# A change to a kernel

A Trainium2 kernel in raw Bass. Each change is traced through the code before it is run; then its result is given, and at the end why.

## The inputs

From the reference program:

~~~python
kernel_name = 'mk_decoder_postln_d2_seqx_r4_4818c7'
~~~

The reference program's inputs, by name, type and shape:

~~~text
x: float32 [32, 128, 256]
ctx_1024: float32 [32, 128, 256]
L0_attn_Wg: float32 [256, 256]
L0_attn_bg: float32 [256]
L0_attn_Wv: float32 [256, 256]
L0_attn_bv: float32 [256]
L0_attn_Wo: float32 [256, 256]
L0_attn_bo: float32 [256]
L0_xattn_Wq: float32 [256, 256]
L0_xattn_bq: float32 [256]
L0_xattn_Wk: float32 [256, 256]
L0_xattn_bk: float32 [256]
L0_xattn_Wv: float32 [256, 256]
L0_xattn_bv: float32 [256]
L0_xattn_Wo: float32 [256, 256]
L0_xattn_bo: float32 [256]
L0_ffn_w_int8: int32 [256, 256]
L0_ffn_weight_scale: float32 []
L0_ffn_bias: float32 [256]
L1_attn_ln_w: float32 [256]
L1_attn_ln_b: float32 [256]
L1_attn_v_w: float32 [512, 256]
L1_attn_v_b: float32 [512]
L1_attn_mx_w: float32 [1152, 256]
L1_attn_mx_b: float32 [1152]
L1_attn_h_w: float32 [256, 512]
L1_attn_h_b: float32 [256]
L1_attn_qk_gamma: float32 [2, 128]
L1_attn_qk_beta: float32 [2, 128]
L1_attn_ema_delta: float32 [256, 16, 1]
L1_attn_ema_alpha: float32 [256, 16, 1]
L1_attn_ema_beta: float32 [256, 16, 1]
L1_attn_ema_gamma: float32 [256, 16]
L1_attn_ema_omega: float32 [256]
L1_attn_rb_alpha: float32 [1, 128]
L1_attn_rb_beta: float32 [1, 128]
L1_xattn_Wq: float32 [1024, 256]
L1_xattn_bq: float32 [1024]
L1_xattn_Wk: float32 [1024, 256]
L1_xattn_bk: float32 [1024]
L1_xattn_Wv: float32 [1024, 256]
L1_xattn_bv: float32 [1024]
L1_xattn_Wo: float32 [256, 1024]
L1_xattn_bo: float32 [256]
L1_ffn_router_w: float32 [8, 256]
L1_ffn_w1: float32 [8, 256, 1024]
L1_ffn_w2: float32 [8, 1024, 256]
~~~

## The kernel

This version passes the check below. Parts that the changes do not touch are left out, as marked.

~~~python
import math
from contextlib import ExitStack
import numpy as np
import concourse.bass as bass
from concourse import mybir
F32 = mybir.dt.float32
BF16 = mybir.dt.bfloat16
I32 = mybir.dt.int32
U32 = mybir.dt.uint32
ALU = mybir.AluOpType
ACT = mybir.ActivationFunctionType
AX = mybir.AxisListType
P = 128
B, S, D = 32, 128, 256
# ... lines 15 to 176 left out
def l0_attn_heads(nc, x_in, gv, va, rn, lno, ln, ident, wo, bo, x_out):
    G = 4
    GUARD = -1e5
    with ExitStack() as stack:
# ... lines 181 to 183 left out
        after = kit.sb("after", [P, P])
# ... lines 185 to 192 left out
        cm = kit.sb("cm", [P, 2, 2, HALF, P])
        wt = kit.sb("wt", [P, 2, HALF, P])
        e = kit.sb("e", [P, 2, 2, HALF, P])
        on3 = kit.sb("on3", [P, 3, HD])
        rd = kit.sb("rd", [P, 2, 2, P])
        et = kit.sb("et", [P, 2, HALF, P])
        st = kit.sb("st", [P, 2, 5, 2, HALF])
        ot = kit.sb("ot", [P, 2, 2, P])
        x, xb = kit.sb("x", [P, 2, D]), kit.sb("xb", [P, 2, D])
        r = kit.sb("r", [P, 2, G, D])
        y = kit.sb("y", [P, G, D])
        stats = kit.sb("stats", [P, 2, 6])
        mv = kit.sb("mv", [P, 2, G, 2])
        lnm = kit.sb("lnm", [P, 2, 4, G])
        neg, half, eps = (kit.sb(n, [P, G]) for n in ("neg", "half", "eps"))
        ps_s = kit.ps("ps_s", [P, 4, 2, 2, P])
        ps_e = [kit.ps(f"ps_e{i}", [P, 4, P]) for i in range(2)]
        ps_a = [kit.ps(f"ps_a{u}", [P, 4, P]) for u in range(2)]
        names = ("w_loaded", "zeroed", "one_set", "set", "after_cut", "guard_set", "identb_set", "parted", "l_padded", "r_padded", "transposed", "ops_copied",
                 "scored", "tanh_done", "corr_done", "corr_masked", "rows_summed", "denom_done", "inv_done", "inv_summed",
                 "suminv_done", "fit_done", "weighted", "exped", "e_transposed", "et_copied",
                 "applied", "inverted", "divided", "multiplied", "x_biased", "residual_done", "stats_done", "mv_done", "ln_step", "ln_done", "normed")
        (w_loaded, zeroed, one_set, set_, after_cut, guard_set, identb_set, parted, l_padded, r_padded, transposed, ops_copied,
         scored, tanh_done, corr_done, corr_masked, rows_summed, denom_done, inv_done, inv_summed,
         suminv_done, fit_done, weighted, exped, e_transposed, et_copied,
         applied, inverted, divided, multiplied, x_biased, residual_done, stats_done, mv_done, ln_step, ln_done, normed) = (kit.sem(n) for n in names)
        x_loaded = [kit.sem(f"x_loaded{b}") for b in range(2)]
        stored = [kit.sem(f"stored{t}") for t in range(G)]
        def walk(steps):
            for s in range(-2, TILES + 8):
                for lag, g in steps:
                    if 0 <= s - lag < TILES:
                        g(s - lag)
        def flat(a):
            return a.rearrange("p u h -> p (u h)")
        def last_of_group(g):
            return lambda n: g(n // G) if n % G == G - 1 else None
        with nc.Block() as block:
            @block.gpsimd
            def _(pool):
                pool.memset(lpad[:, :, :, :], 0.0).then_inc(zeroed, 1)
                pool.memset(rpad[:, :, :, :], 0.0).then_inc(zeroed, 1)
                pool.memset(ones[:, :], 1.0).then_inc(set_, 1)
                pool.memset(on3[:, 0:3:2, :], 1.0).then_inc(parted, 1)
                pool.memset(on3[:, 1, :], 0.0).then_inc(parted, 1)
                pool.memset(after[:, :], 0.0).then_inc(zeroed, 1)
                pool.memset(half[:, :], -0.5).then_inc(set_, 1)
                pool.memset(neg[:, :], -1.0).then_inc(set_, 1)
                pool.memset(eps[:, :], LN_EPS).then_inc(set_, 1)
                pool.wait_ge(zeroed, 3)
                pool.affine_select(out=after[:, :], in_=after[:, :], compare_op=ALU.is_ge, fill=-1e30, base=0,
                                   pattern=[[-1, P]], channel_multiplier=1).then_inc(after_cut, 1)
                pool.memset(lpad[:, :, :, HD + 1:HD + 2], 1.0).then_inc(one_set, 1)
                pool.memset(rpad[:, :, :, HD:HD + 1], 1.0).then_inc(one_set, 1)
                pool.wait_ge(after_cut, 1)
                pool.wait_ge(one_set, 2)
                pool.wait_ge(set_, 4)
                def pads(n):
                    slot_free(pool, transposed, n, 2, 2)
                    pool.tensor_tensor(lpad[:, n % 2, :, 0:HD], gv[:, n, :].rearrange("p (h d) -> p h d", d=HD), spread(rn[:, n, :], HD), ALU.mult)
                    pool.tensor_copy(lpad[:, n % 2, :, HD:HD + 1], lno[:, n, :].unsqueeze(2)).then_inc(l_padded, 1)
                    pool.tensor_copy(rpad[:, n % 2, :, HD + 1:HD + 2], ln[:, n, :].unsqueeze(2)).then_inc(r_padded, 1)
                def mask_corr(n, u):
                    item_done(pool, corr_done, 2 * n + u)
                    slot_free(pool, weighted, 2 * n + u, 4)
                    pool.tensor_tensor(cm[:, n % 2, u, :, :], c[:, u, :, :], after[:, :].unsqueeze(1).to_broadcast([P, HALF, P]),
                                       ALU.add).then_inc(corr_masked, 1)
                def bias_x(n):
                    if n == 0:
                        pool.wait_ge(w_loaded, 32)
                    item_done(pool, x_loaded[n % 2], n // 2, 16)
                    slot_free(pool, residual_done, n, 2)
                    pool.tensor_tensor(xb[:, n % 2, :], x[:, n % 2, :], b_o[:, :], ALU.add).then_inc(x_biased, 1)
                def roots(g):
                    item_done(pool, mv_done, g, G)
                    slot_free(pool, normed, g, 2, G)
                    pool.tensor_tensor(lnm[:, g % 2, 2, :], mv[:, g % 2, :, 1], eps[:, :], ALU.add).then_inc(ln_step, 1)
                    pool.wait_ge(ln_step, 3 * g + 1)
                    pool.tensor_tensor(lnm[:, g % 2, 0, :], lnm[:, g % 2, 2, :], half[:, :], ALU.pow).then_inc(ln_step, 1)
                    pool.wait_ge(ln_step, 3 * g + 2)
# ... lines 273 to 280 stand in the diff
                sp.dma_start(b_o[:, :], bcast(bo)).then_inc(w_loaded, 16)
                def load(n):
                    slot_free(sp, x_biased, n, 2)
                    sp.dma_start(x[:, n % 2, :], x_in[n, :, :]).then_inc(x_loaded[n % 2], 16)
                def store(n):
                    item_done(sp, normed, n)
                    sp.dma_start(x_out[n, :, :], y[:, n % G, :]).then_inc(stored[n % G], 16)
                unrolled(TILES, [(0, load), (8, store)])
                for t in range(G):
                    sp.wait_ge(stored[t], 16 * TILES // G)
            @block.vector
            def _(dve):
                def small(i):
                    return ps_a[0][:, i, 0:H]
                def correlate(n, u):
                    i = 2 * n + u
                    item_done(dve, tanh_done, i)
                    slot_free(dve, corr_masked, i, 2)
                    slot_free(dve, rows_summed, n, 1)
                    dve.scalar_tensor_tensor(out=c[:, u, :, :].rearrange("p (r g) k -> p r g k", g=2),
                                             in0=f[:, u, :, :].rearrange("p (r g) k -> p r g k", g=2),
                                             scalar=1.0, in1=ps_s[:, :, :, 0, :], op0=ALU.add, op1=ALU.mult).then_inc(corr_done, 1)
                def weigh(n, u):
                    i = 2 * n + u
                    item_done(dve, fit_done, n)
                    item_done(dve, corr_masked, i)
                    slot_free(dve, exped, i, 2)
                    dve.tensor_tensor(wt[:, u, :, :], cm[:, n % 2, u, :, :], spread(small(3)[:, HALF * u:HALF * u + HALF], P), ALU.mult).then_inc(weighted, 1)
                def row_sums(n):
                    item_done(dve, corr_done, 2 * n + 1)
                    dve.tensor_reduce(st[:, n % 2, 0, :, :], c[:, :, :, :], AX.X, ALU.add).then_inc(rows_summed, 1)
                    item_done(dve, rows_summed, n)
                    if n + 1 < TILES:
                        dve.wait_ge(ops_copied, 2 * (n + 1) + 1)
                    dve.tensor_scalar(small(1), flat(st[:, n % 2, 0, :, :]), 0.25 / S, 1.0, ALU.mult, ALU.add).then_inc(denom_done, 1)
                    item_done(dve, denom_done, n)
                    slot_free(dve, inv_summed, n, 2)
                    dve.reciprocal(flat(st[:, n % 2, 1, :, :]), small(1)).then_inc(inv_done, 1)
                def fitness(n):
                    item_done(dve, inv_summed, n)
                    dve.reciprocal(small(2), small(0)).then_inc(suminv_done, 1)
                    item_done(dve, suminv_done, n)
                    dve.scalar_tensor_tensor(out=small(3), in0=flat(st[:, n % 2, 1, :, :]), scalar=0.25, in1=small(2),
                                             op0=ALU.mult, op1=ALU.mult).then_inc(fit_done, 1)
                def divide(n):
                    item_done(dve, applied, n)
                    slot_free(dve, divided, n, 2)
                    dve.reciprocal(rd[:, n % 2, :, :], ps_e[0][:, 2:4, :]).then_inc(inverted, 1)
                    item_done(dve, inverted, n)
                    slot_free(dve, multiplied, n, 2)
                    dve.tensor_tensor(ot[:, n % 2, :, :], ps_e[0][:, 0:2, :], rd[:, n % 2, :, :], ALU.mult).then_inc(divided, 1)
                def residual(n):
                    g, t = n // G, n % G
                    item_done(dve, multiplied, n)
                    item_done(dve, x_biased, n)
                    slot_free(dve, normed, n, 2 * G)
                    dve.tensor_tensor(r[:, g % 2, t, :], ps_e[1][:, 0:2, :].rearrange("p a b -> p (a b)"), xb[:, n % 2, :],
                                      ALU.add).then_inc(residual_done, 1)
                    item_done(dve, residual_done, n)
                    slot_free(dve, mv_done, n, 2)
                    dve.bn_stats(stats[:, n % 2, :], r[:, g % 2, t, :]).then_inc(stats_done, 1)
# ... lines 342 to 348 stand in the diff
                pe.wait_ge(identb_set, 1)
                pe.wait_ge(guard_set, 1)
                pe.wait_ge(set_, 4)
                def transposes(n):
                    item_done(pe, l_padded, n)
                    item_done(pe, r_padded, n)
                    for u in range(2):
                        slot_free(pe, ops_copied, 2 * n + u, 2)
                        if u == 0:
                            slot_free(pe, weighted, n, 2, 2)
                        for g in range(2):
                            at = slice(HALF * u + 4 * g, HALF * u + 4 * g + 4)
                            pe.transpose(ps_a[u][:, g, :], lpad[:, n % 2, at, :].rearrange("p r d -> p (r d)"), ident[:, :])
                            last = pe.transpose(ps_a[u][:, 2 + g, :], rpad[:, n % 2, at, :].rearrange("p r d -> p (r d)"), ident[:, :])
                        last.then_inc(transposed, 1)
                def score(n, u):
                    i = 2 * n + u
                    item_done(pe, ops_copied, i)
                    slot_free(pe, corr_done, i, 1)
                    for g in range(2):
                        for q in range(4):
                            pe.matmul(ps_s[:, q, g, 0, :], ops[32 * q:32 * q + HD, n % 2, u, g, :],
                                      ops[32 * q:32 * q + HD, n % 2, u, g, :], start=True, stop=True)
                    for q in range(4):
                        pe.matmul(ps_s[:, q, :, 1, :], identb[:, :], guardb[:, :, :], start=True, stop=False)
                    for g in range(2):
                        for q in range(4):
                            last = pe.matmul(ps_s[:, q, g, 1, :], ops[32 * q:32 * q + 32, n % 2, u, g, :],
                                             ops[32 * q:32 * q + 32, n % 2, u, 2 + g, :], start=False, stop=g == 1)
                    last.then_inc(scored, 1)
                def sum_inverse(n):
                    item_done(pe, inv_done, n)
                    if n + 1 < TILES:
                        pe.wait_ge(ops_copied, 2 * (n + 1) + 1)
                    pe.matmul(ps_a[0][:, 0, 0:H], ones[:, :], flat(st[:, n % 2, 1, :, :]), start=True, stop=True).then_inc(inv_summed, 1)
                def transpose_e(n, j):
                    i = 4 * n + j
                    item_done(pe, exped, 2 * n + j // 2)
                    if j == 0:
                        slot_free(pe, divided, n, 1)
                    elif j == 1:
                        slot_free(pe, residual_done, n, 1)
                    else:
                        pe.wait_ge(et_copied, i - 1)
                    for h in range(4):
                        last = pe.transpose(ps_e[j % 2][:, h, :], e[:, n % 2, j // 2, 4 * (j % 2) + h, :], ident[:, :])
                    last.then_inc(e_transposed, 1)
                def apply(n):
                    if n == 0:
                        pe.wait_ge(parted, 2)
                    item_done(pe, et_copied, n, 4)
                    for u in range(2):
                        for odd in range(2):
                            for j in range(4):
                                g, q = j // 2, 2 * (j % 2) + odd
                                pe.matmul(ps_e[0][32 * j:32 * j + 32, u, :],
                                                 va[:, n, 4 * u + j, odd:odd + 2, :].rearrange("p a d -> p (a d)"),
                                                 et[:, u, 2 * q + g, :], start=odd == 0, stop=odd == 1)
                        for odd in range(2):
                            for j in range(4):
                                g, q = j // 2, 2 * (j % 2) + odd
                                last = pe.matmul(ps_e[0][32 * j:32 * j + 32, 2 + u, :], on3[:, odd:odd + 2, :].rearrange("p a d -> p (a d)"),
                                                 et[:, u, 2 * q + g, :], start=odd == 0, stop=odd == 1)
                    last.then_inc(applied, 1)
                def multiply(n):
                    if n == 0:
                        pe.wait_ge(w_loaded, 32)
                    item_done(pe, divided, n)
                    item_done(pe, et_copied, n, 4)
                    for k in range(2):
# ... lines 419 to 427 stand in the diff
                act.wait_ge(after_cut, 1)
                act.activation(guardb[:, :, :], after[:, :].unsqueeze(1).to_broadcast([P, 2, P]), ACT.Copy, scale=GUARD / -1e30).then_inc(guard_set, 1)
                def copy_ops(n):
                    for u in range(2):
                        i = 2 * n + u
                        item_done(act, transposed, i)
                        slot_free(act, scored, i, 4)
                        act.activation(ops[:, n % 2, u, :, :], ps_a[u][:, :, :], ACT.Copy).then_inc(ops_copied, 1)
                def guard(n, u):
                    i = 2 * n + u
                    item_done(act, scored, i)
                    slot_free(act, corr_done, i, 2)
                    act.activation(f[:, u, :, :].rearrange("p (r g) k -> p r g k", g=2), ps_s[:, :, :, 1, :], ACT.Tanh, scale=0.5).then_inc(tanh_done, 1)
                def exponentials(n, u):
                    i = 2 * n + u
                    item_done(act, weighted, i)
                    slot_free(act, e_transposed, i, 4, 2)
                    act.activation(e[:, n % 2, u, :, :], wt[:, u, :, :], ACT.Exp).then_inc(exped, 1)
                def copy_et(n):
                    slot_free(act, applied, n, 1)
                    for j in range(4):
                        item_done(act, e_transposed, 4 * n + j)
                        act.activation(et[:, j // 2, 4 * (j % 2):4 * (j % 2) + 4, :], ps_e[j % 2][:, :, :], ACT.Copy).then_inc(et_copied, 1)
                def normalise(n):
                    g, t = n // G, n % G
                    item_done(act, ln_done, g)
# ... lines 454 to 460 stand in the diff
        self.stats = kit.sb("ln_stats", [P, 2, 6])
        self.mv = kit.sb("ln_mv", [P, 2, 2])
        self.ve = kit.sb("ln_ve", [P, 2, 1])
        self.rstd = kit.sb("ln_rstd", [P, 2, 1])
        self.half = kit.sb("ln_half", [P, 1])
        self.spare = kit.sb("ln_spare", [P, 1])
        self.eps = kit.sb("ln_eps", [P, 1])
        self.half_set = kit.sem("ln_half_set")
        self.stats_done, self.mv_done = kit.sem("ln_stats_done"), kit.sem("ln_mv_done")
        self.ve_done, self.rstd_done = kit.sem("ln_ve_done"), kit.sem("ln_rstd_done")
    def preset(self, pool):
        pool.memset(self.half[:, :], -0.5).then_inc(self.half_set, 1)
        pool.memset(self.eps[:, :], LN_EPS).then_inc(self.half_set, 1)
        pool.wait_ge(self.half_set, 2)
    def statistics(self, dve, r, n, u, normed):
        dve.bn_stats(self.stats[:, u, :], r).then_inc(self.stats_done, 1)
        item_done(dve, self.stats_done, n)
        slot_free(dve, normed, n, 2)
        if type(n) is not int:
            dve.memset(self.spare[:, :], 0.0)
        dve.bn_aggr(self.mv[:, u, :], self.stats[:, u, :]).then_inc(self.mv_done, 1)
    def root(self, pool, n, u, normed):
        item_done(pool, self.mv_done, n)
        pool.tensor_tensor(self.ve[:, u, :], self.mv[:, u, 1:2], self.eps[:, :], ALU.add).then_inc(self.ve_done, 1)
        item_done(pool, self.ve_done, n)
        slot_free(pool, normed, n, 2)
        pool.tensor_tensor(self.rstd[:, u, :], self.ve[:, u, :], self.half[:, :], ALU.pow).then_inc(self.rstd_done, 1)
    def apply(self, dve, out, r, n, u, normed):
        item_done(dve, self.rstd_done, n)
        dve.tensor_scalar(out, r, self.mv[:, u, 0:1], self.rstd[:, u, :], ALU.subtract, ALU.mult).then_inc(normed, 1)
def attention_output(nc, name, att, w, bo, x_in, x_out):
    feats = att.shape[2]
    chunks = feats // P
    with ExitStack() as stack:
        kit = Kit(nc, stack, name)
        ident = kit.sb("ident", [P, P])
        wo = kit.sb("wo", [P, chunks, D])
        bias = kit.sb("bias", [P, D])
        a = kit.sb("a", [P, 2, feats])
        at = kit.sb("at", [P, 2, feats])
        x = kit.sb("x", [P, 2, D])
        xb = kit.sb("xb", [P, 2, D])
        r = kit.sb("r", [P, 2, D])
        y = kit.sb("y", [P, 2, D])
        ps_t = [kit.ps(f"ps_t{u}", [P, feats]) for u in range(2)]
        ps_y = [kit.ps(f"ps_y{u}", [P, D]) for u in range(2)]
        w_loaded, b_loaded, made = kit.sem("w_loaded"), kit.sem("b_loaded"), kit.sem("ident_made")
        a_loaded = [kit.sem(f"a_loaded{u}") for u in range(2)]
        x_loaded = [kit.sem(f"x_loaded{u}") for u in range(2)]
        stored = [kit.sem(f"stored{u}") for u in range(2)]
        transposed, at_copied, projected = kit.sem("transposed"), kit.sem("at_copied"), kit.sem("projected")
        x_biased, residual_done, normed = kit.sem("x_biased"), kit.sem("residual_done"), kit.sem("normed")
        norm = NormSteps(kit)
        with nc.Block() as block:
            @block.sync
            def _(sp):
                sp.dma_start(wo[:, :, :], w.rearrange("(k p) n -> p k n", p=P)).then_inc(w_loaded, 16)
                sp.dma_start(bias[:, :], bcast(bo)).then_inc(b_loaded, 16)
                def load(k, u):
                    n = 2 * k + u
                    slot_free(sp, transposed, n, 2)
                    sp.dma_start(a[:, u, :], att[n, :, :]).then_inc(a_loaded[u], 16)
                    slot_free(sp, x_biased, n, 2)
                    sp.dma_start(x[:, u, :], x_in[n, :, :]).then_inc(x_loaded[u], 16)
                pipeline(sp, TILES // 2, 2, [(0, load)])
            @block.tensor
            def _(pe):
                pe.wait_ge(made, 2)
                def transposes(k, u):
                    n = 2 * k + u
                    item_done(pe, a_loaded[u], k, 16)
                    slot_free(pe, at_copied, n, 2)
                    for c in range(chunks):
                        last = pe.transpose(ps_t[u][:, c * P:(c + 1) * P], a[:, u, c * P:(c + 1) * P], ident[:, :])
                    last.then_inc(transposed, 1)
                def project(k, u):
                    n = 2 * k + u
                    if type(n) is int and n == 0:
                        pe.wait_ge(w_loaded, 16)
                    item_done(pe, at_copied, n)
# ... lines 541 to 561 left out
            def _(pool):
# ... lines 563 to 565 left out
                def bias_x(k, u):
# ... lines 567 to 572 left out
                pipeline(pool, TILES // 2, 2, [(1, root), (0, bias_x)])
            @block.vector
            def _(dve):
                def residual(k, u):
# ... lines 577 to 583 left out
                def apply(k, u):
                    n = 2 * k + u
                    slot_free(dve, stored[u], k, 1, 16)
                    norm.apply(dve, y[:, u, :], r[:, u, :], n, u, normed)
                pipeline(dve, TILES // 2, 2, [(0, residual), (1, apply)])
        kit.clear_semaphores()
def l0_xattn(nc, x_in, ctx, wq, wk, wv, wo, bq, bk, bv, bo, parity, x_out):
    G = 4
    NG, GP, PAIRS = TILES // G, G * P, H // 2
    with ExitStack() as stack:
# ... lines 594 to 639 left out
        def walk(steps):
            for s in range(-G, TILES + 8):
                for lag, count, f in steps:
                    if 0 <= s - lag < count:
                        f(s - lag)
        def at_part(i, f):
            return (i - G, TILES, lambda n: f(n // G) if n % G == 0 else None)
        with nc.Block() as block:
            @block.gpsimd
            def _(pool):
# ... lines 650 to 662 left out
                def bias_x(g):
# ... lines 664 to 674 left out
                def roots(g):
# ... lines 676 to 684 left out
                walk([(1, TILES, scale_e), at_part(5, bias_x), (G + 3, TILES, lambda n: roots(n // G) if n % G == 0 else None)])
# ... lines 686 to 713 left out
            def _(pe):
# ... lines 715 to 751 left out
                def score(n):
                    g, t = n // G, n % G
                    if n == 0:
                        pe.wait_ge(band_ready, 1)
                        pe.wait_ge(made_b, 1)
                    item_done(pe, k_biased, g, 4)
                    for u in range(2):
                        slot_free(pe, shifted, 2 * n + u, 2)
                        for q in range(2):
                            pe.matmul(ps_s[u][:, q, :, :], identb[:, :], bandb[:, :, :], start=True, stop=False)
                        for c in range(2):
                            for q in range(2):
                                at = slice(32 * (2 * u + q), 32 * (2 * u + q) + 32)
                                last = pe.matmul(ps_s[u][:, q, 2 * c:2 * c + 2, :], qt[at, g % 2, c, t * P:(t + 1) * P],
                                                 kt[at, g % 2, c, :, t * P:(t + 1) * P], start=False, stop=c == 1)
                        last.then_inc(scored, 1)
                def transpose_e(n):
                    for j in range(4):
                        item_done(pe, e_scaled, 2 * n + j // 2)
                        if j == 0:
                            slot_free(pe, ot_copied, n, 1)
                        elif j == 1:
                            slot_free(pe, residual_done, n, 2)
                        else:
                            pe.wait_ge(et_copied, 4 * n + j - 1)
                        for i in range(4):
                            last = pe.transpose(ps_e[j % 2][:, i, :], en[:, n % 2, j // 2, 4 * (j % 2) + i, :], ident[:, :])
                        last.then_inc(e_transposed, 1)
                def apply(n):
# ... lines 781 to 789 left out
                def multiply(n):
# ... lines 791 to 799 left out
                walk([(0, TILES, score), (2, TILES, transpose_e), at_part(0, transposes), at_part(1, project_q), at_part(2, project_k),
                      at_part(3, project_v), (2, TILES, apply), (3, TILES, multiply)])
            @block.scalar
            def _(act):
# ... lines 804 to 825 left out
                def exponentials(n):
                    slot_free(act, e_scaled, n, 2, 2)
                    for u in range(2):
                        item_done(act, shifted, 2 * n + u)
                        act.activation(e[:, n % 2, u, :, :], sx[:, u, :, :], ACT.Exp, scale=HD ** -0.5).then_inc(exped, 1)
                def copy_et(n):
# ... lines 832 to 839 left out
                def normalise(n):
# ... lines 841 to 845 left out
                walk([(2, TILES, copy_et), at_part(0, copy_xct), at_part(1, bias_q), at_part(2, bias_k), (0, TILES, exponentials),
                      (2, TILES, copy_ot), (8, TILES, normalise)])
            @block.vector
            def _(dve):
# ... lines 850 to 878 left out
                def residual(n):
# ... lines 880 to 891 left out
                walk([(0, TILES, shift), (1, TILES, sums), at_part(3, bias_v), (3, TILES, residual)])
        kit.clear_semaphores()
def l0_ffn(nc, x_in, w_int, w_scale, bias_row, ln_w, ln_b, x_out, xn_out):
# ... lines 895 to 897 left out
    with ExitStack() as stack:
# ... lines 899 to 939 left out
        with nc.Block() as block:
# ... lines 941 to 971 left out
            def _(pool):
# ... lines 973 to 981 left out
                def bias_x(g):
# ... lines 983 to 990 left out
                def roots(g):
# ... lines 992 to 1014 left out
                for s in range(NG + 2):
                    if s < NG:
                        rms(s)
                        bias_x(s)
                    if 0 <= s - 1 < NG:
                        roots(s - 1)
# ... lines 1021 to 1023 left out
            def _(act):
# ... lines 1025 to 1036 left out
                def apply(g):
# ... lines 1038 to 1045 left out
                for s in range(1, NG + 2):
# ... lines 1047 to 1050 left out
                    if 0 <= s - 2 < NG:
                        apply(s - 2)
            @block.tensor
            def _(pe):
# ... lines 1055 to 1063 left out
                def multiply(g):
# ... lines 1065 to 1071 left out
                for s in range(NG):
                    transposes(s)
                    multiply(s)
            @block.vector
            def _(dve):
# ... lines 1077 to 1103 left out
                def residual(g):
# ... lines 1105 to 1130 left out
                for s in range(NG + 2):
                    if s < NG:
                        statistics(s)
                    if 0 <= s - 1 < NG:
                        residual(s - 1)
# ... lines 1136 to 1247 left out
def mega_attn(nc, x_in, xn_in, mx_in, m, x_out):
# ... lines 1249 to 1251 left out
    with ExitStack() as stack:
# ... lines 1253 to 1316 left out
        with nc.Block() as block:
# ... lines 1318 to 1370 left out
            def _(act):
# ... lines 1372 to 1399 left out
                def copy_et(g):
# ... lines 1401 to 1410 left out
                for g in range(NG + 1):
# ... lines 1412 to 1416 left out
                    if g < NG:
# ... lines 1418 to 1420 left out
                        copy_et(g)
# ... lines 1422 to 1424 left out
            def _(dve):
# ... lines 1426 to 1517 left out
                def apply(g):
# ... lines 1519 to 1523 left out
                for g in range(NG + 2):
# ... lines 1525 to 1528 left out
                    if 0 <= g - 2:
                        apply(g - 2)
# ... lines 1531 to 1540 left out
            def _(pe):
# ... lines 1542 to 1571 left out
                def score(g):
                    item_done(pe, qk_done, g)
                    slot_free(pe, et_copied, g, 1)
                    for t in range(G):
                        last = pe.matmul(ps_s[:, t, :], qt[:, t * P:(t + 1) * P], kt[:, t * P:(t + 1) * P], start=True, stop=True)
                    last.then_inc(scored, 1)
# ... lines 1578 to 1596 left out
                def transpose_e(g):
                    item_done(pe, e_scaled, g)
                    for t in range(G):
                        last = pe.transpose(ps_s[:, t, :], en[:, t, :], ident[:, :])
                    last.then_inc(e_transposed, 1)
# ... lines 1602 to 1633 left out
                for g in range(NG + 1):
                    if g < NG:
                        project_z(g)
                        project_v(g)
                        score(g)
# ... lines 1639 to 1649 left out
def l1_xattn(nc, x_in, ctx, w, att_out):
# ... lines 1651 to 1657 left out
    with ExitStack() as stack:
# ... lines 1659 to 1688 left out
        with nc.Block() as block:
# ... lines 1690 to 1711 left out
            def _(pe):
# ... lines 1713 to 1736 left out
                def score(n, t, b, j, s):
                    item_done(pe, qk_biased, n)
                    slot_free(pe, shifted, n, 1)
                    for c in range(2):
                        for r in range(2):
                            last = pe.matmul(ps_s[:, r, c, :], qkt[W * r:W * r + W, s, 0, c, :],
                                             qkt[W * r:W * r + W, s, 1, c, :], start=True, stop=True)
                    last.then_inc(scored, 1)
                def transpose_e(n, t, b, j, s):
                    item_done(pe, exped, n)
                    slot_free(pe, et_copied, n, 1)
                    for h in range(QH):
                        last = pe.transpose(ps_e[:, h, :], e[:, s, h, :], ident[:, :])
                    last.then_inc(e_transposed, 1)
                def apply(n, t, b, j, s):
# ... lines 1752 to 1759 left out
                pipeline(pe, rounds, 2 * UNITS, [(3, per_unit8(transpose_e)), (0, per_tile8(transposes)), (2, per_unit8(score)),
                                                 (1, per_unit8(project)), (3, per_unit8(apply))])
            @block.scalar
            def _(act):
# ... lines 1764 to 1768 left out
                def exponentials(n, t, b, j, s):
                    item_done(act, shifted, n)
                    slot_free(act, e_transposed, n, 2)
                    act.activation(e[:, s, :, :], sx[:, s, :, :], ACT.Exp, scale=W ** -0.5).then_inc(exped, 1)
                def copy_et(n, t, b, j, s):
# ... lines 1774 to 1776 left out
                pipeline(act, rounds, 2 * UNITS, [(3, per_unit8(copy_et)), (0, per_tile8(copy_xct)), (2, per_unit8(exponentials))])
            @block.vector
            def _(dve):
# ... lines 1780 to 1798 left out
                def normalise(n, t, b, j, s):
# ... lines 1800 to 1805 left out
                pipeline(dve, rounds, 2 * UNITS, [(2, per_unit8(shift)), (1, per_unit8(add_bias)), (3, per_unit8(normalise))])
# ... lines 1807 to 1830 left out
        before = kit.sb("before", [P, EXPERTS, EXPERTS])
# ... lines 1832 to 1989 left out
def moe_experts(nc, w12, acc, gate, slot, expert, xs, xs_zeroed, ys, x_out):
    FC, Q, WB, XB, HB, YB = FFN // P, GROUP // P, 6, 4, 4, 4
    W2 = 2 * FFN
    with ExitStack() as stack:
# ... lines 1994 to 2020 left out
        with nc.Block() as block:
# ... lines 2022 to 2106 left out
            def _(dve):
# ... lines 2108 to 2133 left out
                def apply(t):
# ... lines 2135 to 2140 left out
                unrolled(TILES, [(0, combine), (YB + 2, apply)])
# ... lines 2142 to 2233 left out
~~~

## The check

Each version is built for the chip and then run in the instruction-level simulator with its race detector on. The run must end, and the outputs must be finite and agree with the reference within bounds. A version can fail by a data race, a semaphore race, a deadlock, NaN or inf, wrong values, a read of memory that it has not written, or a refusal by the build. The simulator fills memory that was never written with NaN and refuses most reads of bytes that still belong to an earlier tile. The race detector takes semaphore waits and drains, with what follows from them, as order. Queue order serves between TensorE's matmuls and transposes, except in the row-tile case below; on another engine it does not order a compute instruction's write after an earlier compute instruction's read, whatever the distance. It also counts as data races, when nothing orders them, two engines on one PSUM bank and 32-partition quadrant, reads included; two matmuls from different row tiles of one tiling mode into one bank and quadrant; and two Pool instructions in which different Q7 cores both read or both write the same 16 partitions, the cores being counted from each operand's start partition. A wait on an engine's compute instruction covers its earlier compute instructions. Most reads of SBUF or PSUM bytes last written under another tensor's name are refused, padding included.

## Change 1, to the kernel above

~~~diff
--- before.py
+++ after.py
@@ -273,8 +273,7 @@
                     pool.tensor_tensor(lnm[:, g % 2, 3, :], mv[:, g % 2, :, 0], lnm[:, g % 2, 0, :], ALU.mult).then_inc(ln_step, 1)
                     pool.wait_ge(ln_step, 3 * g + 3)
                     pool.tensor_tensor(lnm[:, g % 2, 1, :], lnm[:, g % 2, 3, :], neg[:, :], ALU.mult).then_inc(ln_done, 1)
-                walk([(0, lambda n: mask_corr(n, 0)), (-2, pads), (0, lambda n: mask_corr(n, 1)), (2, bias_x),
-                      (4, last_of_group(roots))])
+                walk([(4, last_of_group(roots)), (3, bias_x), (0, lambda n: mask_corr(n, 0)), (-1, pads), (0, lambda n: mask_corr(n, 1))])
             @block.sync
             def _(sp):
                 sp.dma_start(w_o[:, :, :], wo.rearrange("(k p) n -> p k n", p=P)).then_inc(w_loaded, 16)
@@ -342,7 +341,7 @@
                     item_done(dve, stats_done, n)
                     slot_free(dve, ln_done, g, 2)
                     dve.bn_aggr(mv[:, g % 2, t, :], stats[:, n % 2, :]).then_inc(mv_done, 1)
-                walk([(0, lambda n: correlate(n, 0)), (1, lambda n: weigh(n, 0)), (1, lambda n: weigh(n, 1)), (0, lambda n: correlate(n, 1)), (3, residual), (0, row_sums),
+                walk([(0, lambda n: correlate(n, 0)), (3, residual), (1, lambda n: weigh(n, 1)), (1, lambda n: weigh(n, 0)), (0, lambda n: correlate(n, 1)), (0, row_sums),
                       (2, divide), (0, fitness)])
             @block.tensor
             def _(pe):
@@ -419,9 +418,9 @@
                         last = pe.matmul(ps_e[1][:, 0:2, :].rearrange("p a b -> p (a b)"), ot[:, n % 2, k, :], w_o[:, k, :],
                                          start=k == 0, stop=k == 1)
                     last.then_inc(multiplied, 1)
-                walk([(0, lambda n: score(n, 1)), (3, multiply), (-1, transposes), (2, lambda n: transpose_e(n, 0)),
-                      (2, lambda n: transpose_e(n, 1)), (-1, lambda n: score(n, 0)), (2, lambda n: transpose_e(n, 2)),
-                      (2, lambda n: transpose_e(n, 3)), (0, sum_inverse), (2, apply)])
+                walk([(3, multiply), (0, lambda n: score(n, 1)), (2, lambda n: transpose_e(n, 0)), (2, lambda n: transpose_e(n, 1)),
+                      (2, lambda n: transpose_e(n, 2)), (2, lambda n: transpose_e(n, 3)), (-1, transposes), (2, apply), (-1, lambda n: score(n, 0)),
+                      (0, sum_inverse)])
             @block.scalar
             def _(act):
                 act.activation(identb[:, :], ident[:, :], ACT.Copy).then_inc(identb_set, 1)
@@ -454,7 +453,8 @@
                     slot_free(act, stored[t], g, 1, 16)
                     act.activation(y[:, t, :], r[:, g % 2, t, :], ACT.Identity, scale=lnm[:, g % 2, 0, t:t + 1],
                                    bias=lnm[:, g % 2, 1, t:t + 1]).then_inc(normed, 1)
-                walk([(0, lambda n: guard(n, 1)), (1, lambda n: exponentials(n, 0)), (1, lambda n: exponentials(n, 1)), (-1, copy_ops), (2, copy_et), (-1, lambda n: guard(n, 0)), (7, normalise)])
+                walk([(0, lambda n: guard(n, 1)), (2, copy_et), (7, normalise), (-1, copy_ops), (1, lambda n: exponentials(n, 1)),
+                      (1, lambda n: exponentials(n, 0)), (-1, lambda n: guard(n, 0))])
         kit.clear_semaphores()
 class NormSteps:
     def __init__(self, kit):
~~~

### Trace

1. Hunks, in order.
- Pool walk: roots moves to the front, bias_x goes from lag 2 to lag 3, pads from lag -2 to -1. Touches lnm, xb, cm, lpad, rpad.
- DVE walk: residual moves up, and weigh(n,1) now precedes weigh(n,0). Touches r, wt, cm, ps_e[1], ps_a[0], `weighted`.
- PE walk: multiply goes first, all four transpose_e precede transposes, apply moves ahead of score(n,0), sum_inverse goes last. Touches ps_e, ps_a, ps_s.
- ACT walk: copy_et and normalise move up, and exponentials(n,1) now precedes exponentials(n,0). Touches e, et, y, `exped`.

The bodies of item_done and slot_free are left out. Their use fits "count at least k(n+1)" and "count at least k(n-bufs+1) once n >= bufs". TILES is also left out; 32 is taken from B, and the argument below needs only the last two tiles.

2. Orders at step s.
- Pool: roots, bias_x(s-3), mask(s,0), pads(s+1), mask(s,1).
- DVE: corr(s,0), residual(s-3), weigh(s-1,1), weigh(s-1,0), corr(s,1), row_sums(s), divide(s-2), fitness(s).
- PE: multiply(s-3), score(s,1), te(s-2,0..3), transposes(s+1), apply(s-2), score(s+1,0), sum_inverse(s).
- ACT: guard(s,1), copy_et(s-2), normalise(s-7), copy_ops(s+1), exp(s-1,1), exp(s-1,0), guard(s+1,0).

3. Does the start block? At s=-1, pads(0) feeds transposes(0), copy_ops(0), score(0,0) and guard(0,0). At s=0, corr(0,0) takes tanh 1, then score(0,1) takes `corr_done` 1 and guard(0,1) follows. mask(0,0) lets pads(1) run, then transposes(1) and copy_ops(1). row_sums(0) needs `ops_copied` 3, which arrives from that chain, and sum_inverse(0) needs inv_done 1. Every link is reachable.

4. Does a middle trip block, say s=10? multiply(7) needs divide(7), DVE step 9. te(8,1) needs residual(7), which sits after corr(10,0) and needs multiply(7) and bias_x(7), both first or nearly first in their queues at step 10. corr(10,0) needs guard(10,0), ACT step 9. transposes(11) needs `weighted` 20, that is weigh(9,*), which DVE issues before corr(10,1). Those need `exped` 18, from ACT step 9. score(11,0) needs corr(10,1), which needs only guard(10,1) and an old mask. divide(8) needs apply(8), and PE issues that before sum_inverse(10), for which fitness(10) waits. No cycle.

5. Group pieces: roots(1) runs at s=11 and needs `mv_done` 8, from residual(7) on DVE step 10. normalise(4) on ACT step 11 needs roots(1), at the front of Pool step 11. normalise(4) also needs store(0), queued behind load(8), which needs bias_x(6) on Pool step 9. These resolve, and the last tiles only shed waits.

6. The swapped weighs: the count is now `weighted` 2n+1 after u=1 and 2n+2 after u=0. exp(n,1) goes first and waits for 2n+2, so both wt halves are written; exp(n,0) waits for 2n+1, already passed. mask(n,0) overwrites cm[n%2,0] with `slot_free(pool, weighted, 2 * n + u, 4)`, count 2n-3, which now means weigh(n-2,1) and not the reader weigh(n-2,0). Its `item_done(pool, corr_done, 2 * n + u)` waits on corr(n,0), however, and DVE completes weigh(n-2,0) before it in its queue, which a wait on a later DVE instruction covers.

7. wt reuse: weigh(n,1) waits for `exped` 2n, both exponentials of tile n-1. weigh(n,0) waits for 2n-1, but follows on DVE's queue after the stronger wait. Covered.

8. The swapped exponentials: `exped` is 2n+1 after u=1 and 2n+2 after u=0. The PE reader has `item_done(pe, exped, 2 * n + j // 2)`; for j=0 and 1 this is count 2n+1, now given by exp(n,1). Those transposes read `e[:, n % 2, j // 2, ...]`, that is e[...,0,...], which exp(n,0) writes afterwards. Does another wait order them?

9. Middle trips, n=8: te(8,0) is at PE step 10, after score(10,1). That score has `slot_free(pe, corr_done, i, 1)` with i=21, so `corr_done` 21, which is corr(10,0). That waited for guard(10,0), the end of ACT step 9, behind exp(8,0). The transitive order covers the read for every n whose score(n+2,1) exists, n=0 included (corr(2,0), guard(2,0) at ACT step 1).

10. The tail, n=30: te(30,0) is at s=32, where score(32,1) does not exist. The waits before it in that step are multiply(29)'s `divided` 30 and `et_copied` 120, then `exped` 61 and `divided` 30 again. `et_copied` 120 is copy_et(29), ACT step 31, ahead of exp(30,1) and exp(30,0). divide(29) is on DVE step 31, where weigh(30,*) asked only for `exped` 60 and 59. sum_inverse(31) took inv_done 32, from the same DVE step, and no guard(32,0) exists. Thus `exped` 61 is met by exp(30,1) alone, and nothing orders exp(30,0)'s write of e[:,0,0] with PE's read of it.

11. n=31 repeats this: te(31,0) waits for `exped` 63, given by exp(31,1), while exp(31,0) is to write e[:,1,0]. multiply(30) needs copy_et(30), again ahead of the exponentials on ACT. te(31,1) adds only residual(30). The bytes would be those of tile 29, so stale and finite values could follow too.

12. Remaining places: multiply moved ahead of te writes ps_e[1] after `et_copied` of its own tile, and te(n,1) waits for residual(n-1). sum_inverse(s) enters bank ps_a[0] only after `ops_copied` 2s+3 and inv_done s+1, so ACT and DVE have left it. bias_x at lag 3 still precedes residual at lag 3 by `x_biased`. These hold.

13. Weighing: no deadlock shows, and slots and PSUM banks hold. The one fault is the inverted meaning of `exped`, masked in all but the last two tiles and open there between ACT's exp(n,0) and PE's transpose_e(n,0) and (n,1). The race detector should report it as unordered accesses to e before any output is compared. The forecast is a data race.

Verdict before the run: it fails with a data race (chance of passing: 4 in 100).

### Result

The version failed with a data race.

~~~text
RaceCondition: Single-core race (core 0)
READ(l0ah_e) without proper synchronization with prior op WRITE(l0ah_e) which is Activation instruction #371, but this READ is only synchronized with Activation instructions through #370.
Prior Instruction I-7586 : ACT Activation wait:S[l0ah_e_transposed]>=114 out=[dt.float32@l0ah_e_set:[[4096, 128], [1, 1024]]] in=[dt.float32@l0ah_wt_set:[[2048, 128], [1, 1024]], 0, 1, 0] func=ActivationFunctionType.Exp  update:S[l0ah_exped]++1
Current Instruction I-6562 :  PE Matmult wait:S[l0ah_divided]>=30 out=[dt.float32@l0ah_ps_e0_set:[[512, 128], [1, 128]]] in=[dt.float32@l0a_ident_set:[[128, 128], [1, 128]], dt.float32@l0ah_e_set:[[4096, 128], [1, 128]]] start_tensor_calc=True stop_tensor_calc=True is_transpose=True tile_size=(128, 128) tile_position=(0, 0) 
~~~

## Trying a fix

Steps 8 and 10 found this. PE I-6562, waiting for `divided` 30, is a transpose of transpose_e(30,0). Its earlier `exped` 61 covers ACT only through #370, exp(30,1), not I-7586, #371, exp(30,0), whose own wait is 4*30-6=114. A wait for both halves, `exped` 2n+2, closes it and keeps the order.

~~~diff
--- before.py
+++ after.py
@@ -383,5 +383,5 @@
                 def transpose_e(n, j):
                     i = 4 * n + j
-                    item_done(pe, exped, 2 * n + j // 2)
+                    item_done(pe, exped, n, 2)
                     if j == 0:
                         slot_free(pe, divided, n, 1)
~~~

Count 2n+2 is reached only after both exponentials of tile n, so each of the four transpose_e calls is ordered behind its writer, steps 30 and 31 of the tiles included. The risk is a wait cycle, but exp(n,0) asks only for transposes of tile n-2, which PE issues two steps earlier. The swapped weighs stay covered by `corr_done` and the DVE queue. A second fault hidden in the tail is the remaining doubt. Chance of passing: 93 in 100.

The patched version passed the check.

The run confirms that the wait for both halves removes the race and leaves no second fault for the check to find; the patched version was not run on a chip. The patch cures, and gives up only a start before the tile's second exponential. Another place for a cure is the exponentials' order: exp(n,0) would go first again, with `weighted` 2n+2 awaited, since weigh(n,0) now comes second. "asks only for transposes" omits `weighted` 2n+1. "two steps earlier" holds against transpose_e(n,0), at step n+2; against exp(n,0), at step n+1, it is one step. Count 2n+2 rests on `item_done`'s left-out body.

## Why change 1 failed

The deciding rule comes from code and message: a count covers only the increments up to it, whatever the reader's index suggests. Before the change exp(n,0) ran first on ACT, so count 2n+1 named the half that transpose_e(n,0) and (n,1) read. A chip could be harmed too, since the Trainium skill calls the engines independent processors joined only by semaphores. PE could transpose tile 28's stale values (not run).

The trace in hindsight. The forecast was right, by the real cause. Step 8 put the question, step 9 showed the cover for tiles up to 29, and step 10 found it gone at n=30.

Step 4 is false in "needs only guard(10,1) and an old mask": corr(10,1) also waits for `rows_summed` 10, from row_sums(9). That is an earlier DVE instruction, so no cycle follows. Step 12 is false for the last tile in "only after `ops_copied` 2s+3": `if n + 1 < TILES` skips that wait there. ACT has still left the bank, because score(31,0), earlier on PE, waited for `ops_copied` 63.

Step 1's TILES = 32 was an assumption from left-out lines; the wait 114 on an exponential followed by an uncovered read fits it. The bodies of item_done and slot_free were inferred too; the printed waits and the pass of the patched version fit the inferred forms. The stale read at n=31 in step 11 was not run.

To carry over. When a walk swaps the two halves of a tile on an engine whose semaphore counts both, check which half each waited count now names, and test the last tiles, where the later work that ordered them by chance no longer exists.
